# Two-layer transformer: causal attention and mixture-of-experts feed-forward, layer-specific routing

A Trainium2 kernel in raw Bass, and a series of changes to it. Each change is traced through the code, then its result is given.

The kernel runs two transformer layers over four batches of 512 tokens, each with causal attention in 16 steps of four heads, then a routed expert block. One list, `ORDER`, names every stage; PE, ACT, GpSimd and VectorE each walk it and run their part, while the sync queue follows its own sequence of DMAs. Queries and keys are split into three bf16 parts, written to a DRAM scratch and reloaded as stacked matmul operands, with the row maximum in extra rows. PE output rotates through three single PSUM banks read by ACT and two bank pairs read by VectorE, and attention sums go to `pvb`. Counting semaphores, with targets computed from layer, batch and step, order every producer, reader and buffer reuse.

## The inputs

The reference program's inputs, by name, type and shape:

~~~text
L0_attn_x: float32 [4, 512, 128]
L0_attn_W_q: float32 [128, 128]
L0_attn_W_dkv: float32 [128, 32]
L0_attn_W_uk: float32 [32, 128]
L0_attn_W_uv: float32 [32, 128]
L0_attn_W_o: float32 [128, 128]
L0_attn_ln_gamma: float32 [32]
L0_attn_ln_beta: float32 [32]
L0_ffn_Wr: float32 [128, 8]
L0_ffn_br: float32 [8]
L0_ffn_W1: float32 [8, 128, 256]
L0_ffn_b1: float32 [8, 256]
L0_ffn_W2: float32 [8, 256, 128]
L0_ffn_b2: float32 [8, 128]
L0_c: float32 [4, 128]
L0_wmod: float32 [128, 768]
L1_attn_w_attn: float32 [384, 128]
L1_attn_b_attn: float32 [384]
L1_attn_la_attn: float32 [32, 128]
L1_attn_lb_attn: float32 [384, 32]
L1_attn_w_proj: float32 [128, 128]
L1_attn_b_proj: float32 [128]
L1_attn_la_proj: float32 [32, 128]
L1_attn_lb_proj: float32 [128, 32]
L1_ffn_Wr: float32 [128, 8]
L1_ffn_W1: float32 [8, 128, 512]
L1_ffn_b1: float32 [8, 512]
L1_ffn_W2: float32 [8, 512, 128]
L1_ffn_b2: float32 [8, 128]
L1_c: float32 [4, 128]
L1_wmod: float32 [128, 768]
~~~

## The kernel

This version passes the check below. Parts that the changes do not touch are left out, as marked.

~~~python
from contextlib import ExitStack
import numpy as np
import concourse.bass as bass
from concourse import mybir
ALU = mybir.AluOpType
ACT = mybir.ActivationFunctionType
AX = mybir.AxisListType.X
F32 = mybir.dt.float32
BF16 = mybir.dt.bfloat16
U32 = mybir.dt.uint32
LAYERS = 2
B, T, C = 4, 512, 128
P = 128
NI = T // P
NT = B * NI
NH, HD = 16, 8
GH = 4
NG = NH // GH
STEPS = B * NG
LAT = 32
RANK = 32
NE = 8
FC = (2, 4)
CAPACITY = int(T / NE * 1.25)
EPS = 1e-5
SCALE = 1.0 / float(np.sqrt(HD))
FAR = 1e4
MASKED = -1e30
VW = HD + 1
VROW = NH * VW + 32 - VW
Q_PARTS = (0, 1, 0, 1, 0, 2)
K_PARTS = (0, 1, 1, 0, 2, 0)
MAX_ROW = HD * len(Q_PARTS)
HALF = 64
P_SLOTS = 20
W_SLOTS = 4
ST_UNITS = 10
PAIR_UNITS = (((0, 0, 0),), ((0, 1, 0), (0, 3, 384)), ((1, 0, 0),), ((1, 1, 0), (1, 3, 384)),
              ((0, 2, 0), (1, 2, 256)))
PACKS = dict(
    first=(("cT", LAYERS * B, P), ("ident", P, P), ("wmod_first", 2 * C, P)),
    latent=(("wq", 2 * C, P), ("wdkv", LAT, P), ("wuk", 2 * C, LAT), ("wuv", C, LAT), ("lnlat", 2, LAT)),
    rope=(("cosT", T, P), ("sinT", T, P)),
    bits=(("identb", P, P), ("mask_q", P, P), ("mask_k", P, P), ("before", P, P), ("ones", P, P)),
    rest=(("wqkv", 3 * C, P), ("la_attn", C, RANK), ("lb_attn", 3 * C, RANK), ("la_proj", C, RANK),
          ("lb_proj", C, RANK), ("bqk", 2, P), ("bv", C, P), ("bproj", C, 1), ("wo", LAYERS * C, P),
          ("wr", LAYERS * NE, P), ("br", NE, P), ("b1_0", NE * FC[0], P), ("b1_1", NE * FC[1], P),
          ("b2_0", C, NE), ("b2_1", NE, P), ("iota8", NE, P), ("iota_s", CAPACITY, P)))
def build(nc, a, out):
    with ExitStack() as ctx:
        def sb(name, shape, dt=F32):
            return ctx.enter_context(nc.sbuf_tensor(name, shape, dt))
        def sem(name):
            return ctx.enter_context(nc.semaphore(name))
# ... lines 55 to 60 left out
            packs[pack] = sb(pack, [P, sum(n for _, n, _ in items)], BF16 if pack == "bits" else F32)
            at = 0
            for name, n, rows in items:
                loaded[name] = packs[pack][0:rows, at:at + n]
                at += n
        cT, ident, identb = loaded["cT"], loaded["ident"], loaded["identb"]
        mask_q, mask_k = loaded["mask_q"], loaded["mask_k"]
        before, ones = loaded["before"], loaded["ones"]
        cosT, sinT = loaded["cosT"], loaded["sinT"]
        wmod_first = loaded["wmod_first"]
        wq, wuk = (loaded[n].rearrange("p (v c) -> p v c", v=2) for n in ("wq", "wuk"))
        wuv, wdkv, lnlat = loaded["wuv"], loaded["wdkv"], loaded["lnlat"]
        wqkv, bqk, bv, bproj = loaded["wqkv"], loaded["bqk"], loaded["bv"], loaded["bproj"]
# ... lines 74 to 133 left out
        NS = NE * CAPACITY
# ... lines 135 to 141 left out
        bank = [ctx.enter_context(nc.psum_tensor(f"bank{i}", [P, 512], F32)) for i in range(3)]
        pair = [ctx.enter_context(nc.psum_tensor(f"pair{i}", [P, 2, 512], F32)) for i in range(2)]
        pvb = ctx.enter_context(nc.psum_tensor("pvb", [P, 512], F32))
        scr_q = nc.dram_tensor("scr_q", (B, NH, MAX_ROW + 3, T), BF16, kind="Internal").ap()
        scr_k = nc.dram_tensor("scr_k", (B, NH, MAX_ROW, T), BF16, kind="Internal").ap()
        scr_m = nc.dram_tensor("scr_m", (B, NG, 48, P), BF16, kind="Internal").ap()
# ... lines 148 to 161 left out
        ln_xn, h_ready, latn_ready, latT_ready = sem("ln_xn"), sem("h_ready"), sem("latn_ready"), sem("latT_ready")
        rotated, biased, split, v_ready = sem("rotated"), sem("biased"), [sem(f"split_{n}") for n in "qk"], sem("v_ready")
        scr_done = [[sem(f"scr_{n}{b}") for b in range(B)] for n in "qk"]
        op_loaded = [[sem(f"op_loaded{i}_{g}") for g in range(NG)] for i in range(2)]
        reduced, msplit, m_copied = sem("reduced"), sem("msplit"), sem("m_copied")
        m_out, m_in = [sem(f"m_out{g}") for g in range(NG)], [sem(f"m_in{g}") for g in range(NG)]
        weights, pv_done, pv_copied = sem("weights"), sem("pv_done"), sem("pv_copied")
        o_step, oT_ready, gated, x_done = sem("o_step"), sem("oT_ready"), sem("gated"), sem("x_done")
        logits_read, route_step, exp_in, exp_out = sem("logits_read"), sem("route_step"), sem("exp_in"), sem("exp_out")
        gate_ready, gT_ready, acc_step, hidden0 = sem("gate_ready"), sem("gT_ready"), sem("acc_step"), sem("hidden0")
        acc_started = sem("acc_started")
        chosen, pos_ready, gsplit, xsplit = sem("chosen"), sem("pos_ready"), sem("gsplit"), sem("xsplit")
        slots_ready, slotsT_ready = sem("slots_ready"), sem("slotsT_ready")
# ... lines 175 to 177 left out
        REDUCTIONS = (1, 3, 4, 6, 7)
        FIRST_MOD = [(0, 0), (0, 1)]
        OTHER_MOD = [(L, j) for L in range(LAYERS) for j in range(6) if (L, j) not in FIRST_MOD]
# ... lines 181 to 186 left out
        def _(sp):
            xv = a["L0_attn_x"].rearrange("b (i p) c -> b p i c", p=P)
            def load(pack):
                sp.dma_start(packs[pack][:], a[pack]).then_inc(ld[pack], 16)
            load("first")
            sp.dma_start(x[:, 0:NI, :], xv[0]).then_inc(ld_x[0], 16)
            load("latent")
            load("rope")
            sp.dma_start(x[:, NI:2 * NI, :], xv[1]).then_inc(ld_x[1], 16)
            load("bits")
            sp.dma_start(scr_q[:, :, MAX_ROW:, :], a["zeros"]).then_inc(tail_q, 16)
            for par in range(2):
                rows = slice(par * HALF + MAX_ROW, (par + 1) * HALF)
                sp.dma_start(qop[rows], a["tail_q"]).then_inc(tail_q, 16)
            def key_tails(i):
                for par in range(2):
                    rows = slice(par * HALF + MAX_ROW, (par + 1) * HALF)
                    sp.dma_start(kop[rows, i, par::2, :], a["tail_k"]).then_inc(tail_k[i], 16)
            sp.wait_ge(cleared, 1)
            key_tails(0)
            for b in range(2, B):
                sp.dma_start(x[:, b * NI:(b + 1) * NI, :], xv[b]).then_inc(ld_x[b], 16)
            sp.dma_start(wmod, a["wmod"]).then_inc(ld_mod, 16)
            def load_expert(e):
                k = e % W_SLOTS
                if e >= W_SLOTS:
                    sp.wait_ge(y_split, 5 * (e - W_SLOTS + 1))
                sp.dma_start(w1_1[:, k, :], a["L1_ffn_W1"][e]).then_inc(ld_exp[k], 16)
                sp.dma_start(w2_1[:, k], a["L1_ffn_W2"][e].rearrange("(k p) n -> p k n", p=P))\
                  .then_inc(ld_exp[k], 16)
            def write_parts(L, b):
                for n, (scr, blocks) in enumerate(((scr_q, Q_PARTS), (scr_k, K_PARTS))):
                    for part, ready in enumerate((1, 3, 4)):
                        sp.wait_ge(split[n], 4 * (L * B + b) + ready)
                        for r in range(len(blocks)):
                            if blocks[r] == part:
                                sp.dma_start(scr[b, :, r * HD:(r + 1) * HD, :], parts[:, n, part, :])\
                                  .then_inc(scr_done[n][b], 16)
            def load_operands(L, b):
                if L == 0 and b < 2:
                    sp.wait_ge(tail_q, 48)
                    sp.wait_ge(tail_k[b], 32)
                sp.wait_ge(scr_done[0][b], 96 * (L + 1))
                sp.wait_ge(scr_done[1][b], 96 * (L + 1))
                for g in range(NG):
                    gs = L * STEPS + b * NG + g
                    if gs >= 2 * NG:
                        sp.wait_ge(pv_done, gs - 2 * NG + 1)
                    for par in range(2):
                        heads = slice(g * GH + par, (g + 1) * GH, 2)
                        row = par * HALF
                        sp.dma_start(qop[row:row + MAX_ROW + 3, b % 2, 2 * g:2 * g + 2, :],
                                     scr_q[b, heads].rearrange("h r t -> r h t")).then_inc(op_loaded[b % 2][g], 16)
                        sp.dma_start(kop[row:row + MAX_ROW, b % 2, heads, :],
                                     scr_k[b, heads].rearrange("h r t -> r h t")).then_inc(op_loaded[b % 2][g], 16)
            for L in range(LAYERS):
                write_parts(L, 0)
                load_operands(L, 0)
                if L == 0:
                    load("rest")
                    sp.wait_ge(pool_init, 5)
                    key_tails(1)
                write_parts(L, 1)
                load_operands(L, 1)
                if L == 0:
                    sp.dma_start(w1_0, a["L0_ffn_W1"].rearrange("e p n -> p e n")).then_inc(ld_moe, 16)
                    sp.dma_start(w2_0.rearrange("p e k n -> p (e k) n"),
                                 a["L0_ffn_W2"].rearrange("e (k p) n -> p (e k) n", p=P)).then_inc(ld_moe, 16)
                write_parts(L, 2)
                if L == 1:
                    sp.wait_ge(acc_step, B * NE * NI)
                    for e in range(W_SLOTS):
                        load_expert(e)
# ... lines 260 to 265 left out
            for b in range(B):
                sp.wait_ge(x_done, (2 * LAYERS - 1) * B + b + 1)
                sp.dma_start(ov[b], x[:, b * NI:(b + 1) * NI, :]).then_inc(stored, 16)
            sp.wait_ge(stored, 16 * B)
        @block.gpsimd
        def _(pool):
            nc.gpsimd.memset(negh[:], -0.5).then_inc(pool_init, 1)
            nc.gpsimd.memset(onesf[:], 1.0).then_inc(pool_init, 1)
            pool.wait_ge(pool_init, 2)
            def clear(k):
                if k == 0:
                    nc.gpsimd.memset(vaug[:], 1.0).then_inc(pool_init, 1)
                else:
                    nc.gpsimd.memset(kop[:, 1, (k - 1) * 8:k * 8, :], 0.0).then_inc(pool_init, 1)
            def stat(L, half, b):
                n = (2 * L + half) * B + b
                pool.wait_ge(ln_mv, NI * (n + 1))
                nc.gpsimd.tensor_scalar(ve[:, b, :], mv[:, b, :, 1], EPS, None, ALU.add).then_inc(ln_ve, 1)
                pool.wait_ge(ln_ve, n + 1)
                nc.gpsimd.tensor_tensor(rstd[:, b, :], ve[:, b, :], negh[:], ALU.pow).then_inc(ln_rstd, 1)
            def lat(b):
                pool.wait_ge(lat_mv, NI * (b + 1))
                nc.gpsimd.tensor_scalar(lve[:], lmv[:, :, 1], EPS, None, ALU.add).then_inc(lat_ve, 1)
                pool.wait_ge(lat_ve, b + 1)
                nc.gpsimd.tensor_tensor(lrstd[:], lve[:], negh[:], ALU.pow).then_inc(lat_rstd, 1)
            def max_turn(L, s):
                b, g = divmod(s, NG)
                gs = L * STEPS + s
                pool.wait_ge(m_copied, gs + 1)
                pool.dma_start(scr_m[b, g], mT[:, s % 2, :]).then_inc(m_out[g], 16)
                pool.wait_ge(m_out[g], 16 * (L * B + b + 1))
                src = scr_m[b, g].rearrange("(r part k) q -> r part k q", r=2, part=3)
                for par in range(2):
                    row = par * HALF + MAX_ROW
                    pool.dma_start(qop[row:row + 3, b % 2, 2 * g:2 * g + 2, :].rearrange("p j (i q) -> p (j i) q", i=NI),
                                   src[par]).then_inc(m_in[g], 16)
            work = dict(clear=clear, stat=stat, lat=lat, max_turn=max_turn)
            for name, *at in ORDER:
                if name in work:
                    work[name](*at)
        @block.scalar
        def _(act):
            nb = [0]
            def next_bank():
                nb[0] += 1
                act.wait_ge(bank_full, nb[0])
                return bank[(nb[0] - 1) % 3]
            def silus():
                act.wait_ge(ld["first"], 16)
                nc.scalar.activation(silu[:, 0, :], cT[:], ACT.Exp, scale=-1.0).then_inc(act_silu, 1)
            def turn(L, half, b):
                src = next_bank()
                if L == half == b == 0:
# ... lines 319 to 321 left out
                nc.scalar.activation(hT[:, b * T:(b + 1) * T], src[:], ACT.Identity,
                                     scale=modT[:, L, 3 * half + 1, b:b + 1],
                                     bias=modT[:, L, 3 * half, b:b + 1]).then_inc(h_ready, 1)
            def gate_factors(L, half):
                src = next_bank()
                nc.scalar.activation(gates[:, L * B:(L + 1) * B, half, :],
                                     src[:].rearrange("p (b c) -> p b c", b=B), ACT.Copy).then_inc(factors, 1)
            def lat_turn(b):
                src = next_bank()
                act.wait_ge(ld["latent"], 16)
                nc.scalar.activation(latT[:], src[0:LAT, :], ACT.Identity, scale=lnlat[:, 0:1],
                                     bias=lnlat[:, 1:2]).then_inc(latT_ready, 1)
            def bias_qk(b):
                for n in range(2):
                    src = next_bank()
                    act.wait_ge(split[n], 4 * (B + b))
                    nc.scalar.activation(full[:, n, :], src[:], ACT.Identity, bias=bqk[:, n:n + 1])\
                        .then_inc(biased, 1)
            def split_part(L, b, n, k):
                if k % 2:
                    return
                base = 4 * (L * B + b)
                if k == 0:
                    if L == 0:
                        act.wait_ge(rotated, 6 * b + 3 * n + 3)
                    else:
                        act.wait_ge(biased, 2 * b + n + 1)
                    if L * B + b:
                        act.wait_ge(scr_done[n][(b - 1) % B], 96 * (L + (b > 0)))
                    nc.scalar.activation(parts[:, n, 0, :], full[:, n, :], ACT.Copy).then_inc(split[n], 1)
                else:
                    act.wait_ge(split[n], base + 2)
                    nc.scalar.activation(parts[:, n, 1, :], rot[:, n, :], ACT.Copy).then_inc(split[n], 1)
            def scores_k(L, s, u):
                src = next_bank()
                gs = L * STEPS + s
                if u == 0 and gs >= 2:
                    act.wait_ge(pv_done, gs - 1)
                nc.scalar.activation(pw[:, (s % 2) * ST_UNITS + u, :], src[:], ACT.Exp, scale=SCALE)\
                    .then_inc(weights, 1)
# ... lines 362 to 369 left out
            def out_turn(L, b):
                src = next_bank()
                nc.scalar.activation(oT[:], src[:], ACT.Copy).then_inc(oT_ready, 1)
            def weigh_copy(L, s):
                gs = L * STEPS + s
                act.wait_ge(pv_done, gs + 1)
                if gs >= 2:
                    act.wait_ge(o_step, 2 * (gs - 1))
                nc.scalar.activation(oT4[:, gs % 2, :], pvb[:], ACT.Copy).then_inc(pv_copied, 1)
            def route_exp(L, b):
                ts = slice(b * NI, (b + 1) * NI)
                act.wait_ge(exp_in, L * B + b + 1)
                if L == 0:
                    nc.scalar.activation(wk[:, 1, ts], wk[:, 0, ts], ACT.Exp).then_inc(exp_out, 1)
                else:
                    nc.scalar.activation(ex[:, ts, :], lgs[:, ts, :], ACT.Exp).then_inc(exp_out, 1)
# ... lines 386 to 393 left out
            def dispatch(b, k):
                src = next_bank()
                nc.scalar.activation(bufT[:, k * 4:(k + 1) * 4, b, :],
                                     src[:, 0:4 * CAPACITY].rearrange("p (e n) -> p e n", e=4), ACT.Identity,
                                     scale=modT[:, 1, 4, b:b + 1], bias=modT[:, 1, 3, b:b + 1])\
                    .then_inc(buf_ready, 1)
            def slots_turn(b, i):
                src = next_bank()
                nc.scalar.activation(slotsT[b][:, :, i * P:(i + 1) * P],
                                     src[0:CAPACITY, :].bitcast(BF16).rearrange("p (e n) -> p e n", e=NE),
                                     ACT.Copy).then_inc(slotsT_ready, 1)
            def expert_hidden(e):
                for f in range(FC[1]):
                    src = next_bank()
                    nc.scalar.activation(hid1[:, e % 2, f, :], src[:, 0:B * CAPACITY], ACT.Relu,
                                         bias=b1[1][:, e, f:f + 1]).then_inc(hidden1, 1)
            def expert_out(e):
                src = next_bank()
                nc.scalar.activation(oT4[:, e % 2, 0:B * CAPACITY], src[:, 0:B * CAPACITY], ACT.Identity,
                                     bias=b2_1[:, e:e + 1]).then_inc(yT_ready, 1)
# ... lines 414 to 420 left out
        def _(pe):
# ... lines 422 to 424 left out
            def next_pair(*reader):
                n = np_[0] % 2
                np_[0] += 1
                if pair_read[n]:
                    pe.wait_ge(*pair_read[n])
                pair_read[n] = reader
                return pair[n]
            def next_bank(*reader):
                n = nb[0] % 3
                nb[0] += 1
                if bank_read[n]:
                    pe.wait_ge(*bank_read[n])
                bank_read[n] = reader
                return bank[n]
# ... lines 439 to 458 left out
            def low_rank():
                pe.wait_ge(ld["rest"], 16)
                u = next_pair(updated, 2)
                mm(u[:, 0, 0:3 * C], la_attn[:], lb_attn[:], start=True, stop=True)
                mm(u[:, 1, 0:C], la_proj[:], lb_proj[:], start=True, stop=True).then_inc(pair_full, 1)
# ... lines 464 to 479 left out
            def rotate_q(b):
                u = next_pair(rotated, 6 * b + 2)
                for v in range(2):
                    last = mm(u[:, v, :], wq[:, v, :], hT[:, b * T:(b + 1) * T], start=True, stop=True)
                last.then_inc(pair_full, 1)
            def lat_turn(b):
                dst = next_bank(latT_ready, b + 1)
                pe.wait_ge(latn_ready, NI * (b + 1))
                for i in range(NI):
                    last = nc.tensor.transpose(dst[0:LAT, i * P:(i + 1) * P], latn[:, i, :], ident[:])
                last.then_inc(bank_full, 1)
            def rotate_k(b):
                u = next_pair(rotated, 6 * b + 5)
                pe.wait_ge(latT_ready, b + 1)
                for v in range(2):
                    last = mm(u[:, v, :], wuk[:, v, :], latT[:], start=True, stop=True)
                last.then_inc(pair_full, 1)
# ... lines 497 to 514 left out
            def scores_q(L, s, k):
                b, g = divmod(s, NG)
                if L == s == k == 0:
                    pe.wait_ge(ld["bits"], 16)
                if k == 0:
                    pe.wait_ge(op_loaded[b % 2][g], 64 * (L * 2 + b // 2 + 1))
# ... lines 521 to 532 left out
                last.then_inc(pair_full, 1)
            def max_turn(L, s):
                dst = next_bank(m_copied, L * STEPS + s + 1)
                pe.wait_ge(msplit, 4 * (L * STEPS + s + 1))
                tb = dst[0:48, :].bitcast(BF16)[:, 0:P]
                nc.tensor.transpose(tb, mparts[:, s % 2].rearrange("p a b c -> p (a b c)"), identb[:])\
                    .then_inc(bank_full, 1)
            def scores_k(L, s, k):
                b, g = divmod(s, NG)
                if k == 0:
                    pe.wait_ge(m_in[g], 32 * (L * B + b + 1))
                dst = next_bank(weights, ST_UNITS * (L * STEPS + s) + k + 1)
                pr, k2 = divmod(k, 5)
                for hh, j, c0 in PAIR_UNITS[k2]:
                    head = g * GH + 2 * pr + hh
                    n = T - j * P
                    mm(dst[:, c0:c0 + n], kop[:, b % 2, head, j * P:(j + 1) * P],
                       qop[:, b % 2, head // 2, j * P:T], start=True, stop=False)
                    last = mm(dst[:, c0:c0 + P], identb[:], mask_k[:], start=False, stop=True)
                last.then_inc(bank_full, 1)
            def weigh(L, s):
                b, g = divmod(s, NG)
                gs = L * STEPS + s
                if g == 0:
                    pe.wait_ge(v_ready, NI * (L * B + b + 1))
                if gs >= 1:
                    pe.wait_ge(pv_copied, gs)
                pe.wait_ge(weights, ST_UNITS * (gs + 1))
                where = {}
                for pr in range(2):
                    for k2, unit in enumerate(PAIR_UNITS):
                        for hh, j, c0 in unit:
                            where[2 * pr + hh, j] = ((s % 2) * ST_UNITS + 5 * pr + k2, c0)
                for j in range(NI):
                    for h in range(GH):
                        slot, c0 = where[h, j]
                        col = (g * GH + h) * VW
                        last = mm(pvb[32 * h:32 * h + 32, j * P:T], vaug[:, b * NI + j, col:col + 32],
                                  pw[:, slot, c0:c0 + T - j * P], start=(j == 0), stop=(j == NI - 1))
                last.then_inc(pv_done, 1)
            def normalise(L, s):
                gs = L * STEPS + s
                u = next_pair(o_step, 2 * (gs + 1))
                pe.wait_ge(pv_copied, gs + 1)
                for i in range(NI):
                    last = nc.tensor.transpose(u[:, 0, i * P:(i + 1) * P], oT4[:, gs % 2, i * P:(i + 1) * P],
                                               ident[:])
                last.then_inc(pair_full, 1)
            def out_turn(L, b):
                dst = next_bank(oT_ready, L * B + b + 1)
                pe.wait_ge(o_step, 2 * (L * STEPS + (b + 1) * NG))
                for i in range(NI):
                    last = nc.tensor.transpose(dst[:, i * P:(i + 1) * P], o_nat[:, b % 2, i, :], ident[:])
                last.then_inc(bank_full, 1)
            def project(L, b):
                u = next_pair(gated, 2 * L * B + b + 1)
                pe.wait_ge(oT_ready, L * B + b + 1)
# ... lines 590 to 604 left out
            def gate_turn(b):
                u = next_pair(gT_ready, b + 1)
                pe.wait_ge(gate_ready, b + 1)
                for i in range(NI):
                    last = nc.tensor.transpose(u[0:NE, 0, i * P:(i + 1) * P], gate[:, b * NI + i, :], ident[:])
                last.then_inc(pair_full, 1)
            def acc_start(b):
                u = next_pair(acc_started, b + 1)
                pe.wait_ge(gT_ready, b + 1)
                for i in range(NI):
                    last = mm(u[:, 0, i * C:(i + 1) * C], gT[:, i * P:(i + 1) * P], b2_0[:], start=True, stop=True)
                last.then_inc(pair_full, 1)
# ... lines 617 to 642 left out
            def dispatch(b, k):
                dst = next_bank(buf_ready, 2 * b + k + 1)
                pe.wait_ge(xsplit, 4 * (b + 1))
                pe.wait_ge(slots_ready, NI * (b + 1))
                rows = parts[:, b % 2].rearrange("p n (i c) -> p n i c", i=NI)
                for i in range(NI):
                    for part in range(3):
                        last = mm(dst[:, 0:4 * CAPACITY], rows[:, part, i, :], slots[b % 2][:, i, 4 * k:4 * k + 4, :],
                                  start=(i + part == 0), stop=(i == NI - 1 and part == 2))
                last.then_inc(bank_full, 1)
            def slots_turn(b, i):
                dst = next_bank(slotsT_ready, NI * b + i + 1)
                tb = dst[0:CAPACITY, :].bitcast(BF16)
                for e in range(NE):
                    last = nc.tensor.transpose(tb[:, e * P:(e + 1) * P], slots[b % 2][:, i, e, :], identb[:])
                last.then_inc(bank_full, 1)
# ... lines 659 to 717 left out
        def _(v):
            V = nc.vector
            npair = [0]
            def next_pair():
                n = npair[0]
                npair[0] += 1
                v.wait_ge(pair_full, n + 1)
                return pair[n % 2]
            def tiles_of(b):
                return slice(b * NI, (b + 1) * NI)
# ... lines 728 to 757 left out
            def clear_first():
                V.memset(kop[:, 0, :, :], 0.0).then_inc(cleared, 1)
# ... lines 760 to 766 left out
            def stat(L, half, b):
# ... lines 768 to 775 left out
                for i in range(NI):
                    v.wait_ge(ln_stat, NI * n + i + 1)
                    V.bn_aggr(mv[:, b, i, :], stats[:, b, i, :]).then_inc(ln_mv, 1)
            def norm(L, half, b):
                n = (2 * L + half) * B + b
                v.wait_ge(ln_mv, NI * (n + 1))
                v.wait_ge(ln_rstd, n + 1)
                for i in range(NI):
                    t = b * NI + i
                    V.tensor_scalar(xn[:, t, :], x[:, t, :], mv[:, b, i, 0:1], rstd[:, b, i:i + 1],
                                    ALU.subtract, ALU.mult).then_inc(ln_xn, 1)
            def lat(b):
                u = next_pair()
                if b:
# ... lines 790 to 795 left out
                for i in range(NI):
                    v.wait_ge(lat_stat, NI * b + i + 1)
                    V.bn_aggr(lmv[:, i, :], lstats[:, i, :]).then_inc(lat_mv, 1)
            def lat_norm(b):
                v.wait_ge(lat_mv, NI * (b + 1))
                v.wait_ge(lat_rstd, b + 1)
                if b:
                    v.wait_ge(latT_ready, b)
                for i in range(NI):
                    V.tensor_scalar(latn[:, i, :], latc[:, i, :], lmv[:, i, 0:1], lrstd[:, i:i + 1],
                                    ALU.subtract, ALU.mult).then_inc(latn_ready, 1)
            def split_part(L, b, n, k):
                if k % 2 == 0:
                    return
                base = 4 * (L * B + b)
                v.wait_ge(split[n], base + k)
                if k == 1:
                    V.tensor_tensor(rot[:, n, :], full[:, n, :], parts[:, n, 0, :], ALU.subtract).then_inc(split[n], 1)
                else:
                    V.tensor_tensor(parts[:, n, 2, :], rot[:, n, :], parts[:, n, 1, :], ALU.subtract)\
                        .then_inc(split[n], 1)
            def rotate(b, n):
                u = next_pair()
                done = 6 * b + 3 * n
                if b:
                    v.wait_ge(split[n], 4 * b)
                if b == n == 0:
                    v.wait_ge(ld["rope"], 16)
                V.tensor_tensor(full[:, n, :], u[:, 0, :], cosT[:], ALU.mult).then_inc(rotated, 1)
                V.tensor_tensor(rot[:, n, :], u[:, 1, :], sinT[:], ALU.mult).then_inc(rotated, 1)
                v.wait_ge(rotated, done + 2)
                V.tensor_tensor(full[:, n, :], full[:, n, :], rot[:, n, :], ALU.add).then_inc(rotated, 1)
            def rotate_q(b):
                rotate(b, 0)
            def rotate_k(b):
                rotate(b, 1)
            def values(L, b):
                u = next_pair()
                if L * B + b == 0:
                    v.wait_ge(pool_init, 3)
                dst = vaug[:, tiles_of(b), 0:NH * VW].rearrange("p i (h k) -> p i h k", k=VW)[:, :, :, 0:HD]
                src = u[:, 0, :].rearrange("p (i h k) -> p i h k", i=NI, h=NH)
# ... lines 838 to 894 left out
            def project(L, b):
                residual(next_pair()[:, 0, :].rearrange("p (i c) -> p i c", i=NI), L, 0, b)
# ... lines 897 to 915 left out
            def r(ins):
                nroute[0] += 1
                ins.then_inc(route_step, 1)
                v.wait_ge(route_step, nroute[0])
            def bc(col):
                return col.unsqueeze(2).to_broadcast([P, NI, NE])
# ... lines 922 to 955 left out
            def gate_turn(b):
                u = next_pair()
                if b:
                    v.wait_ge(acc_started, b)
                V.tensor_copy(gT[:], u[0:NE, 0, :]).then_inc(gT_ready, 1)
            def acc_start(b):
                u = next_pair()
                V.tensor_copy(acc[:, tiles_of(b), :], u[:, 0, :].rearrange("p (t c) -> p t c", t=NI))\
                    .then_inc(acc_started, 1)
            def position(b):
                u = next_pair()
                v.wait_ge(chosen, 2 * (b + 1))
                V.tensor_tensor(pos[:, tiles_of(b)], u[:, 0, 0:NI * NE].rearrange("p (t e) -> p t e", e=NE),
                                away[:, tiles_of(b)], ALU.add).then_inc(pos_ready, 1)
# ... lines 970 to 982 left out
            def gate_residual(b):
                v.wait_ge(acc_step, NI * NE * (b + 1))
                residual(acc[:, tiles_of(b), :], 0, 1, b)
            def split_gates(b):
                ts = tiles_of(b)
                v.wait_ge(gate_ready, B + b + 1)
# ... lines 989 to 991 left out
                v.wait_ge(gsplit, 4 * b + 1)
                V.tensor_tensor(gres[:], gate[:, ts], gparts[:, ts, :, 0], ALU.subtract).then_inc(gsplit, 1)
                v.wait_ge(gsplit, 4 * b + 2)
                V.tensor_copy(gparts[:, ts, :, 1], gres[:]).then_inc(gsplit, 1)
                v.wait_ge(gsplit, 4 * b + 3)
                V.tensor_tensor(gparts[:, ts, :, 2], gres[:], gparts[:, ts, :, 1], ALU.subtract)\
                    .then_inc(gsplit, 1)
            def split_rows(b):
                v.wait_ge(ln_xn, NI * (3 * B + b + 1))
                if b < 2:
                    v.wait_ge(scr_done[b][B - 1], 96 * LAYERS)
                    v.wait_ge(split[b], 4 * LAYERS * B)
                else:
                    v.wait_ge(buf_ready, 2 * (b - 1))
# ... lines 1006 to 1009 left out
                v.wait_ge(xsplit, 4 * b + 1)
                V.tensor_tensor(res, src, dst[:, 0, :], ALU.subtract).then_inc(xsplit, 1)
                v.wait_ge(xsplit, 4 * b + 2)
                V.tensor_copy(dst[:, 1, :], res).then_inc(xsplit, 1)
                v.wait_ge(xsplit, 4 * b + 3)
                V.tensor_tensor(dst[:, 2, :], res, dst[:, 1, :], ALU.subtract).then_inc(xsplit, 1)
            def fill_slots(b):
                v.wait_ge(pos_ready, b + 1)
                if b == 0:
                    v.wait_ge(pv_done, STEPS + (B - 1) * NG)
                elif b > 1:
                    v.wait_ge(slot_w_ready, b - 1)
                for i in range(NI):
                    V.tensor_tensor(slots[b % 2][:, i], iota_s[:].unsqueeze(1).to_broadcast([P, NE, CAPACITY]),
                                    pos[:, b * NI + i, :].unsqueeze(2).to_broadcast([P, NE, CAPACITY]),
                                    ALU.is_equal).then_inc(slots_ready, 1)
            def slot_weights(b):
                u = next_pair()
                V.tensor_reduce(slot_w[0:CAPACITY, :, b], u[0:CAPACITY, 0, 0:3 * NE].rearrange("p (e k) -> p e k", e=NE),
                                AX, ALU.add).then_inc(slot_w_ready, 1)
            def expert_turn(e):
                v.wait_ge(y_turned, e + 1)
                if e == 0:
# ... lines 1033 to 1043 left out
                v.wait_ge(y_split, 5 * e + 2)
                V.tensor_tensor(res, y, dst[:, 0, :], ALU.subtract).then_inc(y_split, 1)
                v.wait_ge(y_split, 5 * e + 3)
                V.tensor_copy(dst[:, 1, :], res).then_inc(y_split, 1)
                v.wait_ge(y_split, 5 * e + 4)
                V.tensor_tensor(dst[:, 2, :], res, dst[:, 1, :], ALU.subtract).then_inc(y_split, 1)
            def finish(b):
                v.wait_ge(summed, b + 1)
                residual(pair[b // 2][:, b % 2, :].rearrange("p (i c) -> p i c", i=NI), 1, 1, b)
# ... lines 1053 to 1059 left out
            for name, *at in ORDER:
                if name in work:
                    work[name](*at)
def with_extras(base, extras):
    out, k = [], 0
    for n, stage in enumerate(base):
        out.append(stage)
        upto = len(extras) * (n + 1) // len(base)
        out += extras[k:upto]
        k = upto
    return out
SPACE = ("space",)
def norm_stages(L, half, b):
    return [("stat", L, half, b), SPACE, ("norm", L, half, b), SPACE, ("turn", L, half, b)]
def split_stages(L, b, n):
    return [("split_part", L, b, n, k) for k in range(4)]
def input_stages(L, b):
    if L == 0:
        queries, keys = split_stages(L, b, 0), split_stages(L, b, 1)
        return [("lat", b), ("lat_norm", b), ("rotate_q", b), ("lat_turn", b)] + queries + \
               [("rotate_k", b)] + keys + [("values", L, b)]
    queries, keys = split_stages(L, b, 0), split_stages(L, b, 1)
    return [("bias_qk", b)] + [stage for two in zip(queries, keys) for stage in two] + [("values", L, b)]
def routing_stages(L, b):
    out = norm_stages(L, 1, b) + [("logits", L, b), ("route_exp", L, b), ("route", L, b)]
    return out + ([("gate_turn", b), ("acc_start", b)] if L == 0 else [("position", b)])
LEAD = 3
def attention_step(L, s, extras):
    base = []
    later = {0: 0, 2: 1, 4: 2, 6: 3, 8: 4}
    for u in range(ST_UNITS):
        base.append(("scores_k", L, s, u))
        if u in later and s + LEAD < STEPS:
            base.append(("scores_q", L, s + LEAD, later[u]))
        if u == 3 and s + LEAD - 1 < STEPS:
            base.append(("max_turn", L, s + LEAD - 1))
        if s and u == 3:
            base.append(("weigh", L, s - 1))
        if s and u == 4:
            base.append(("weigh_copy", L, s - 1))
        if s and u == 7:
            base.append(("normalise", L, s - 1))
    return with_extras(base, extras)
def first_scores(L):
    out = []
    for s in range(LEAD):
        out += [("scores_q", L, s, k) for k in range(5)]
        if s:
            out.append(("max_turn", L, s - 1))
    return out
def attention_stages(L, more):
    out = []
    pending = []
    for s in range(STEPS):
        extras = list(more.get(s, []))
        b, r = divmod(s, NG)
        if b:
            done = routing_stages(L, b - 1)
            extras = {0: [], 1: [("out_turn", L, b - 1), ("project", L, b - 1)] + done[:2], 2: done[2:7],
                      3: done[7:]}[r] + extras
        out += attention_step(L, s, extras)
    return out
def tail_stages(L):
    return ([("weigh", L, STEPS - 1), ("weigh_copy", L, STEPS - 1)],
            [("normalise", L, STEPS - 1), ("out_turn", L, B - 1), ("project", L, B - 1)] + routing_stages(L, B - 1))
def order():
    n = [norm_stages(0, 0, b) for b in range(B)]
    out = [("silus",)] + n[0][:1] + [("modulation", 0), ("clear", 0)] + n[0][1:] + n[1][:1] + [("clear_first",)]
    one, two = input_stages(0, 0), input_stages(0, 1)
    out += one[:9] + n[1][1:3] + one[9:] + n[1][3:] + [("clear", 1)] + two[:3] + [("clear", 2)]
    factors = [("modulation", 1)] + [("gate_factors", L, half) for L in range(LAYERS) for half in range(2)]
    out += with_extras(first_scores(0), two[3:] + n[2] + n[3] + factors + [("low_rank",)])
    out += attention_stages(0, {0: input_stages(0, 2)[:7], 1: input_stages(0, 2)[7:],
                                4: input_stages(0, 3)[:7], 5: input_stages(0, 3)[7:]})
    now, tail = tail_stages(0)
    out += now
    groups = []
    for b in range(B):
        for e in range(NE):
            nth = b * NE + e
            if nth == 0:
                groups.append([("hidden", 0)])
            groups.append(([("hidden", nth + 1)] if nth + 1 < B * NE else []) + [("outputs", nth)])
    flat = groups[0]
    g = groups[1:]
    later = [[("gate_residual", b)] + norm_stages(1, 0, b) + input_stages(1, b) for b in range(B)]
    flat += sum(with_extras(g[0:NE], [[t] for t in tail]), [])
    flat += sum(with_extras(g[NE:2 * NE], [[t] for t in later[0]]), [])
    first = first_scores(1)
    cut = len(first) // 2
    flat += sum(with_extras(g[2 * NE:3 * NE], [[t] for t in with_extras(first[:cut], later[1])]), [])
    flat += sum(with_extras(g[3 * NE:], [[t] for t in with_extras(first[cut:], later[2])]), [])
    out += flat
    def prepare(b):
        return [("split_gates", b), ("split_rows", b), ("fill_slots", b)]
    def dispatch(b):
        return [("dispatch", b, 0), ("dispatch", b, 1)] + [("slots_turn", b, i) for i in range(NI)] + \
               [("slot_weights", b)]
    out += attention_stages(1, {0: later[3][:6], 1: later[3][6:11], 2: later[3][11:],
                                13: prepare(0)[:2], 14: prepare(0)[2:] + prepare(1)[:2], 15: prepare(1)[2:]})
    now, tail = tail_stages(1)
    two, three = prepare(2), prepare(3)
    extras = tail[:4] + two[:1] + tail[4:6] + two[1:2] + tail[6:9] + two[2:] + tail[9:] + three[:1]
    out += now + with_extras(dispatch(0) + dispatch(1), extras)
    out += with_extras(dispatch(2), three[1:]) + dispatch(3)
    out += [("expert_hidden", 0), ("expert_out", 0), ("expert_hidden", 1)]
    for e in range(NE):
        out.append(("expert_turn", e))
        if e + 1 < NE:
            out.append(("expert_out", e + 1))
        if e + 2 < NE:
            out.append(("expert_hidden", e + 2))
        out.append(("combine", e))
    return out + [("finish", b) for b in range(B)]
ORDER = order()
def kernel(**inputs):
    import ml_dtypes
    import concourse.bacc as bacc
    from concourse.bass_utils import run_bass_kernel_spmd
# ... lines 1179 to 1182 left out
    swap = np.arange(C).reshape(NH, 2, HD // 2)[:, ::-1].reshape(C)
    def beside(*parts):
        return np.concatenate(parts, 1)
    items = dict(
# ... lines 1187 to 1196 left out
    for L in range(LAYERS):
        items[f"b1_{L}"] = ins[f"L{L}_ffn_b1"].reshape(NE, FC[L], P).transpose(2, 0, 1).reshape(P, NE * FC[L])
    row, col = np.arange(P)[:, None], np.arange(P)[None, :]
    items["ident"] = np.eye(P, dtype=f32)
    items["identb"] = np.eye(P, dtype=f32).astype(bf)
    items["mask_q"] = np.where(col > row, MASKED, 0).astype(bf)
    items["mask_k"] = np.where(row > col, MASKED, 0).astype(bf)
    items["before"] = (row < col).astype(bf)
    items["ones"] = np.ones((P, P), bf)
    items["iota8"] = np.repeat(np.arange(NE, dtype=f32)[None], P, 0)
    items["iota_s"] = np.repeat(np.arange(CAPACITY, dtype=f32)[None], P, 0)
    half = HD // 2
    inv_freq = (f32(1.0) / f32(10000.0) ** (np.arange(half, dtype=f32) / f32(half))).astype(f32)
    angles = (inv_freq[:, None] * np.arange(T, dtype=f32)[None]).astype(f32)
    cos, sin = np.cos(angles), np.sin(angles)
    items["cosT"] = np.tile(cos, (C // half, 1)).astype(f32)
    items["sinT"] = np.tile(np.concatenate([-sin, sin]), (NH, 1)).astype(f32)
# ... lines 1214 to 1225 left out
    aps = {k: nc.dram_tensor(f"in_{k}", x.shape, mybir.dt.from_np(x.dtype), kind="ExternalInput").ap()
           for k, x in arrays.items()}
    out = nc.dram_tensor("out_0", (B, T, C), F32, kind="ExternalOutput").ap()
# ... lines 1229 to 1232 left out
~~~

## The check

Each version is built for the chip and then run in the instruction-level simulator with its race detector on. The run must end, and the outputs must be finite and agree with the reference within bounds. A version can fail by a data race (a PSUM bank conflict among them), a semaphore race, a deadlock, NaN or inf, wrong values, a read of memory that it has not written, or a refusal by the build. The simulator fills memory that was never written with NaN and refuses most reads of bytes that still belong to an earlier tile.

## Change 1, to the kernel above

~~~diff
--- before.py
+++ after.py
@@ -215,13 +215,11 @@
                 sp.dma_start(w2_1[:, k], a["L1_ffn_W2"][e].rearrange("(k p) n -> p k n", p=P))\
                   .then_inc(ld_exp[k], 16)
             def write_parts(L, b):
-                for n, (scr, blocks) in enumerate(((scr_q, Q_PARTS), (scr_k, K_PARTS))):
-                    for part, ready in enumerate((1, 3, 4)):
-                        sp.wait_ge(split[n], 4 * (L * B + b) + ready)
-                        for r in range(len(blocks)):
-                            if blocks[r] == part:
-                                sp.dma_start(scr[b, :, r * HD:(r + 1) * HD, :], parts[:, n, part, :])\
-                                  .then_inc(scr_done[n][b], 16)
+                for n, (scr, order_) in enumerate(((scr_q, Q_PARTS), (scr_k, K_PARTS))):
+                    sp.wait_ge(split[n], 4 * (L * B + b + 1))
+                    for r, part in enumerate(order_):
+                        sp.dma_start(scr[b, :, r * HD:(r + 1) * HD, :], parts[:, n, part, :])\
+                          .then_inc(scr_done[n][b], 16)
             def load_operands(L, b):
                 if L == 0 and b < 2:
                     sp.wait_ge(tail_q, 48)
~~~

`write_parts` now waits once per operand for the whole split and then issues the six DMAs in row order, instead of waiting separately for each part. Two things are to be checked: whether `split[n]` at `4 * (L * B + b + 1)` implies that all three slices of `parts[:, n]` are written, and whether that count can be reached without any DMA that the sync queue issues after the wait.

Each batch and operand has four `split_part` stages. ACT writes `parts[:, n, 0, :]`; VectorE waits `base + 1` and writes `rot`; ACT waits `base + 2` and writes `parts[:, n, 1, :]`; VectorE waits `base + 3` and writes `parts[:, n, 2, :]`. Each adds one, so `4 * (L * B + b + 1)`, which is `base + 4`, stands only after all three slices. The six DMAs add 96, as `load_operands` expects per layer.

ACT's `k == 0` stage waits on `scr_done[n][(b - 1) % B]`, the previous batch's DMAs, which an earlier `write_parts` issued on the same queue. Stages 1 to 3 wait on `split[n]` alone. The old loop also ended each operand at `base + 4`, so the only DMAs now behind that wait are those of parts 0 and 1 of the same operand.

Their completions are awaited by `load_operands`, by the next batch's `k == 0` and by `split_rows`. All three follow `k == 3` of this batch, so the wait closes no circle, and the next overwrite of `parts` still waits for all six DMAs.

Verdict: it passes the check.

Result: the version passed the check.

## Change 2, to the kernel above

~~~diff
--- before.py
+++ after.py
@@ -1016,7 +1016,7 @@
             def fill_slots(b):
                 v.wait_ge(pos_ready, b + 1)
                 if b == 0:
-                    v.wait_ge(pv_done, STEPS + (B - 1) * NG)
+                    v.wait_ge(pv_done, LAYERS * STEPS)
                 elif b > 1:
                     v.wait_ge(slot_w_ready, b - 1)
                 for i in range(NI):
@@ -1068,16 +1068,15 @@
         out += extras[k:upto]
         k = upto
     return out
-SPACE = ("space",)
 def norm_stages(L, half, b):
-    return [("stat", L, half, b), SPACE, ("norm", L, half, b), SPACE, ("turn", L, half, b)]
+    return [("stat", L, half, b), ("norm", L, half, b), ("turn", L, half, b)]
 def split_stages(L, b, n):
     return [("split_part", L, b, n, k) for k in range(4)]
 def input_stages(L, b):
     if L == 0:
         queries, keys = split_stages(L, b, 0), split_stages(L, b, 1)
-        return [("lat", b), ("lat_norm", b), ("rotate_q", b), ("lat_turn", b)] + queries + \
-               [("rotate_k", b)] + keys + [("values", L, b)]
+        return [("lat", b), ("lat_norm", b), ("rotate_q", b), ("lat_turn", b)] + queries[:2] + \
+               [("rotate_k", b)] + queries[2:] + keys + [("values", L, b)]
     queries, keys = split_stages(L, b, 0), split_stages(L, b, 1)
     return [("bias_qk", b)] + [stage for two in zip(queries, keys) for stage in two] + [("values", L, b)]
 def routing_stages(L, b):
@@ -1115,20 +1114,24 @@
         b, r = divmod(s, NG)
         if b:
             done = routing_stages(L, b - 1)
-            extras = {0: [], 1: [("out_turn", L, b - 1), ("project", L, b - 1)] + done[:2], 2: done[2:7],
-                      3: done[7:]}[r] + extras
+            extras += {0: [], 1: [("out_turn", L, b - 1)], 2: [("project", L, b - 1)] + done[:1],
+                       3: done[1:4]}[r]
+        if r == 0 and b > 1:
+            extras = routing_stages(L, b - 2)[4:] + extras
         out += attention_step(L, s, extras)
     return out
 def tail_stages(L):
+    last = routing_stages(L, B - 1)
     return ([("weigh", L, STEPS - 1), ("weigh_copy", L, STEPS - 1)],
-            [("normalise", L, STEPS - 1), ("out_turn", L, B - 1), ("project", L, B - 1)] + routing_stages(L, B - 1))
+            routing_stages(L, B - 2)[4:] + [("normalise", L, STEPS - 1), ("out_turn", L, B - 1),
+                                            ("project", L, B - 1)] + last)
 def order():
     n = [norm_stages(0, 0, b) for b in range(B)]
     out = [("silus",)] + n[0][:1] + [("modulation", 0), ("clear", 0)] + n[0][1:] + n[1][:1] + [("clear_first",)]
     one, two = input_stages(0, 0), input_stages(0, 1)
-    out += one[:9] + n[1][1:3] + one[9:] + n[1][3:] + [("clear", 1)] + two[:3] + [("clear", 2)]
+    out += one[:7] + n[1][1:] + one[7:9] + [("clear", 1)] + one[9:] + two[:2] + [("clear", 2)]
     factors = [("modulation", 1)] + [("gate_factors", L, half) for L in range(LAYERS) for half in range(2)]
-    out += with_extras(first_scores(0), two[3:] + n[2] + n[3] + factors + [("low_rank",)])
+    out += with_extras(first_scores(0), two[2:] + n[2] + n[3] + factors + [("low_rank",)])
     out += attention_stages(0, {0: input_stages(0, 2)[:7], 1: input_stages(0, 2)[7:],
                                 4: input_stages(0, 3)[:7], 5: input_stages(0, 3)[7:]})
     now, tail = tail_stages(0)
@@ -1147,21 +1150,17 @@
     flat += sum(with_extras(g[NE:2 * NE], [[t] for t in later[0]]), [])
     first = first_scores(1)
     cut = len(first) // 2
-    flat += sum(with_extras(g[2 * NE:3 * NE], [[t] for t in with_extras(first[:cut], later[1])]), [])
-    flat += sum(with_extras(g[3 * NE:], [[t] for t in with_extras(first[cut:], later[2])]), [])
+    flat += sum(with_extras(g[2 * NE:3 * NE], [[t] for t in later[1] + first[:cut]]), [])
+    flat += sum(with_extras(g[3 * NE:], [[t] for t in later[2] + first[cut:]]), [])
     out += flat
-    def prepare(b):
-        return [("split_gates", b), ("split_rows", b), ("fill_slots", b)]
+    out += attention_stages(1, {0: later[3][:5], 1: later[3][5:10], 2: later[3][10:]})
+    now, tail = tail_stages(1)
     def dispatch(b):
-        return [("dispatch", b, 0), ("dispatch", b, 1)] + [("slots_turn", b, i) for i in range(NI)] + \
-               [("slot_weights", b)]
-    out += attention_stages(1, {0: later[3][:6], 1: later[3][6:11], 2: later[3][11:],
-                                13: prepare(0)[:2], 14: prepare(0)[2:] + prepare(1)[:2], 15: prepare(1)[2:]})
-    now, tail = tail_stages(1)
-    two, three = prepare(2), prepare(3)
-    extras = tail[:4] + two[:1] + tail[4:6] + two[1:2] + tail[6:9] + two[2:] + tail[9:] + three[:1]
-    out += now + with_extras(dispatch(0) + dispatch(1), extras)
-    out += with_extras(dispatch(2), three[1:]) + dispatch(3)
+        return [("split_gates", b), ("split_rows", b), ("fill_slots", b), ("dispatch", b, 0), ("dispatch", b, 1)] + \
+               [("slots_turn", b, i) for i in range(NI)] + [("slot_weights", b)]
+    out += with_extras(now + dispatch(0) + dispatch(1), tail[:-len(routing_stages(1, B - 1)) + 3])
+    out += with_extras(dispatch(2), tail[-len(routing_stages(1, B - 1)) + 3:])
+    out += dispatch(3)
     out += [("expert_hidden", 0), ("expert_out", 0), ("expert_hidden", 1)]
     for e in range(NE):
         out.append(("expert_turn", e))
~~~

The stage order is rebuilt: `SPACE` goes, routing is spread over later steps, `prepare` is folded into `dispatch`, and `fill_slots` waits for all of `pv_done`. Two things are to be checked: whether the new slices of `routing_stages` and `input_stages` place every stage once and after its producers, and whether `dispatch` stages mixed with the attention tail can meet their waits and reuse buffers only after their last readers.

`routing_stages` now has `stat`, `norm`, `turn`, `logits` as entries 0 to 3. For batch `b - 1`, step `r` = 2 emits `done[:1]` and `r` = 3 emits `done[1:4]`. Entries 4 onward follow at steps 8 and 12 for batches 0 and 1 and in `tail_stages` for batch 2; batch 3 is whole in `last`. Each stage stands once, and no two batches' routing interleaves. The 14 entries of `one` are cut at 7 and 9, those of `two` at 2, those of `later[3]` at 5 and 10, without gap. `rotate_k` uses index 1 of `full` and `rot`, the query split index 0.

PE, ACT, GpSimd and VectorE walk one `ORDER`. `now` holds the 32nd `weigh`, ahead of `fill_slots(0)`. `tail[:-4]`, before `dispatch(2)`, holds batch 3's `norm`; `tail[-4:]`, before `dispatch(3)`, holds its `route` and `position`.

For reuse, `split_rows` waits for `scr_done` at 192 and `split` at 32, then for `buf_ready` at 2 and 4; `fill_slots` waits for `slot_w_ready` at 1 and 2, behind every reader of that slot.

Verdict: it passes the check.

Result: the version passed the check.

## Change 3, to the kernel above

This one passes the check and is taken as given; a later change starts from it.

~~~diff
--- before.py
+++ after.py
@@ -299,7 +299,18 @@
                     row = par * HALF + MAX_ROW
                     pool.dma_start(qop[row:row + 3, b % 2, 2 * g:2 * g + 2, :].rearrange("p j (i q) -> p (j i) q", i=NI),
                                    src[par]).then_inc(m_in[g], 16)
-            work = dict(clear=clear, stat=stat, lat=lat, max_turn=max_turn)
+            def split_part(L, b, n, k):
+                if k % 2 == 0 or n == 0 or b == 0:
+                    return
+                base = 4 * (L * B + b)
+                pool.wait_ge(split[n], base + k)
+                if k == 1:
+                    nc.gpsimd.tensor_tensor(rot[:, n, :], full[:, n, :], parts[:, n, 0, :], ALU.subtract)\
+                        .then_inc(split[n], 1)
+                else:
+                    nc.gpsimd.tensor_tensor(parts[:, n, 2, :], rot[:, n, :], parts[:, n, 1, :], ALU.subtract)\
+                        .then_inc(split[n], 1)
+            work = dict(clear=clear, stat=stat, lat=lat, max_turn=max_turn, split_part=split_part)
             for name, *at in ORDER:
                 if name in work:
                     work[name](*at)
@@ -805,7 +816,7 @@
                     V.tensor_scalar(latn[:, i, :], latc[:, i, :], lmv[:, i, 0:1], lrstd[:, i:i + 1],
                                     ALU.subtract, ALU.mult).then_inc(latn_ready, 1)
             def split_part(L, b, n, k):
-                if k % 2 == 0:
+                if k % 2 == 0 or n == 1 and b > 0:
                     return
                 base = 4 * (L * B + b)
                 v.wait_ge(split[n], base + k)
@@ -1164,11 +1175,12 @@
     out += with_extras(dispatch(2), three[1:]) + dispatch(3)
     out += [("expert_hidden", 0), ("expert_out", 0), ("expert_hidden", 1)]
     for e in range(NE):
-        out.append(("expert_turn", e))
         if e + 1 < NE:
-            out.append(("expert_out", e + 1))
+            out += [("expert_turn", e), ("expert_out", e + 1)]
         if e + 2 < NE:
             out.append(("expert_hidden", e + 2))
+        if e == NE - 2:
+            out.append(("expert_turn", NE - 1))
         out.append(("combine", e))
     return out + [("finish", b) for b in range(B)]
 ORDER = order()
~~~

## Change 4, on top of change 3

~~~diff
--- before.py
+++ after.py
@@ -1131,8 +1131,10 @@
         out += attention_step(L, s, extras)
     return out
 def tail_stages(L):
+    last = routing_stages(L, B - 1)
     return ([("weigh", L, STEPS - 1), ("weigh_copy", L, STEPS - 1)],
-            [("normalise", L, STEPS - 1), ("out_turn", L, B - 1), ("project", L, B - 1)] + routing_stages(L, B - 1))
+            routing_stages(L, B - 2)[4:] + [("normalise", L, STEPS - 1), ("out_turn", L, B - 1),
+                                            ("project", L, B - 1)] + last)
 def order():
     n = [norm_stages(0, 0, b) for b in range(B)]
     out = [("silus",)] + n[0][:1] + [("modulation", 0), ("clear", 0)] + n[0][1:] + n[1][:1] + [("clear_first",)]
~~~

The tail of each layer's attention now begins with `routing_stages(L, B - 2)[4:]`, before the last `normalise`, `out_turn`, `project` and routing stages. Two things are to be checked: whether PE, ACT, GpSimd and VectorE reach every wait with the count it expects when these stages are added to those `attention_stages` emits, and whether the `tail` slices in `order` keep `split_rows` behind the `norm` it needs.

`attention_stages` is as in the version it starts from: with `b` = 3 the extras are `done[:2]`, `done[2:7]` and `done[7:]` of `routing_stages(L, 2)`, all ten entries in layer 0. The new front of `tail_stages` names entries 4 to 9 once more, and the four engines walk them again with the same arguments, so every wait value computed from the arguments is the same.

First comes `("turn", 0, 1, 2)`. PE reads `xn` of batch 2 behind `ln_xn` at 28, which is `NI` times 7 and was reached before the first `turn`. By now `acc_start(2)` is in VectorE's queue, copying the bias sums into `acc`, which by its declaration in the lines left out occupies the storage of `xn`. It signals `acc_started`, so a met `ln_xn` leaves that write and PE's transposes unordered.

In `order`, `split_rows(2)` still follows batch 2's `norm` in the attention steps, and `split_rows(3)` in `three[1:]` follows all of `tail`. A further fault stands later: the extra `gate_turn` lifts `gT_ready` to 4 before batch 3's copy, releasing `acc_start(3)` early. `turn` precedes it.

Verdict: it fails with a data race.

Result: the version failed with a data race.

~~~text
RaceCondition: Single-core race (core 0)
READ(xn) without proper synchronization with prior op WRITE(xn) which is DVE instruction #477, but this READ is only synchronized with DVE instructions through #476.
Prior Instruction I-8351 : DVE TensorCopy wait:S[pair_full]>=126 out=[dt.float32@xn_set+1024:[[2048, 128], [1, 512]]] in=[dt.float32@pair1_set:[[1024, 128], [1, 512]]]  update:S[acc_started]++1
Current Instruction I-4026 :  PE Matmult wait:S[ln_xn]>=28 out=[dt.float32@bank0_set:[[512, 128], [1, 128]]] in=[dt.float32@first_set+8:[[392, 128], [1, 128]], dt.float32@xn_set+1024:[[2048, 128], [1, 128]]] start_tensor_calc=True stop_tensor_calc=True is_transpose=True tile_size=(128, 128) tile_position=(0, 0) 
~~~

## Change 5, on top of change 2

~~~diff
--- before.py
+++ after.py
@@ -198,15 +198,15 @@
             for par in range(2):
                 rows = slice(par * HALF + MAX_ROW, (par + 1) * HALF)
                 sp.dma_start(qop[rows], a["tail_q"]).then_inc(tail_q, 16)
-            def key_tails(i):
+            for i in range(2):
+                sp.wait_ge(*((cleared, 1), (pool_init, 5))[i])
                 for par in range(2):
                     rows = slice(par * HALF + MAX_ROW, (par + 1) * HALF)
                     sp.dma_start(kop[rows, i, par::2, :], a["tail_k"]).then_inc(tail_k[i], 16)
-            sp.wait_ge(cleared, 1)
-            key_tails(0)
-            for b in range(2, B):
-                sp.dma_start(x[:, b * NI:(b + 1) * NI, :], xv[b]).then_inc(ld_x[b], 16)
-            sp.dma_start(wmod, a["wmod"]).then_inc(ld_mod, 16)
+                if i == 0:
+                    for b in range(2, B):
+                        sp.dma_start(x[:, b * NI:(b + 1) * NI, :], xv[b]).then_inc(ld_x[b], 16)
+                    sp.dma_start(wmod, a["wmod"]).then_inc(ld_mod, 16)
             def load_expert(e):
                 k = e % W_SLOTS
                 if e >= W_SLOTS:
@@ -215,13 +215,11 @@
                 sp.dma_start(w2_1[:, k], a["L1_ffn_W2"][e].rearrange("(k p) n -> p k n", p=P))\
                   .then_inc(ld_exp[k], 16)
             def write_parts(L, b):
-                for n, (scr, blocks) in enumerate(((scr_q, Q_PARTS), (scr_k, K_PARTS))):
-                    for part, ready in enumerate((1, 3, 4)):
-                        sp.wait_ge(split[n], 4 * (L * B + b) + ready)
-                        for r in range(len(blocks)):
-                            if blocks[r] == part:
-                                sp.dma_start(scr[b, :, r * HD:(r + 1) * HD, :], parts[:, n, part, :])\
-                                  .then_inc(scr_done[n][b], 16)
+                for n, (scr, order_) in enumerate(((scr_q, Q_PARTS), (scr_k, K_PARTS))):
+                    sp.wait_ge(split[n], 4 * (L * B + b + 1))
+                    for r, part in enumerate(order_):
+                        sp.dma_start(scr[b, :, r * HD:(r + 1) * HD, :], parts[:, n, part, :])\
+                          .then_inc(scr_done[n][b], 16)
             def load_operands(L, b):
                 if L == 0 and b < 2:
                     sp.wait_ge(tail_q, 48)
@@ -244,8 +242,6 @@
                 load_operands(L, 0)
                 if L == 0:
                     load("rest")
-                    sp.wait_ge(pool_init, 5)
-                    key_tails(1)
                 write_parts(L, 1)
                 load_operands(L, 1)
                 if L == 0:
@@ -1074,9 +1070,8 @@
     return [("split_part", L, b, n, k) for k in range(4)]
 def input_stages(L, b):
     if L == 0:
-        queries, keys = split_stages(L, b, 0), split_stages(L, b, 1)
-        return [("lat", b), ("lat_norm", b), ("rotate_q", b), ("lat_turn", b)] + queries[:2] + \
-               [("rotate_k", b)] + queries[2:] + keys + [("values", L, b)]
+        return [("lat", b), ("rotate_q", b), ("lat_norm", b)] + split_stages(L, b, 0) + \
+               [("lat_turn", b), ("rotate_k", b)] + split_stages(L, b, 1) + [("values", L, b)]
     queries, keys = split_stages(L, b, 0), split_stages(L, b, 1)
     return [("bias_qk", b)] + [stage for two in zip(queries, keys) for stage in two] + [("values", L, b)]
 def routing_stages(L, b):
@@ -1127,11 +1122,11 @@
                                             ("project", L, B - 1)] + last)
 def order():
     n = [norm_stages(0, 0, b) for b in range(B)]
-    out = [("silus",)] + n[0][:1] + [("modulation", 0), ("clear", 0)] + n[0][1:] + n[1][:1] + [("clear_first",)]
+    out = [("silus",)] + n[0][:1] + [("modulation", 0), ("clear", 0)] + n[0][1:] + [("clear_first",)]
     one, two = input_stages(0, 0), input_stages(0, 1)
-    out += one[:7] + n[1][1:] + one[7:9] + [("clear", 1)] + one[9:] + two[:2] + [("clear", 2)]
+    out += one[:2] + n[1][:1] + one[2:7] + n[1][1:] + one[7:9] + [("clear", 1), ("clear", 2)] + one[9:] + two[:3]
     factors = [("modulation", 1)] + [("gate_factors", L, half) for L in range(LAYERS) for half in range(2)]
-    out += with_extras(first_scores(0), two[2:] + n[2] + n[3] + factors + [("low_rank",)])
+    out += with_extras(first_scores(0), two[3:] + n[2] + n[3] + factors + [("low_rank",)])
     out += attention_stages(0, {0: input_stages(0, 2)[:7], 1: input_stages(0, 2)[7:],
                                 4: input_stages(0, 3)[:7], 5: input_stages(0, 3)[7:]})
     now, tail = tail_stages(0)
~~~

Both key-tail loads now stand ahead of the first `write_parts`, which now waits for a whole split, and layer 0's input stages put `rotate_q` before `lat_norm` and `lat_turn` after the query split. Two things are to be checked: whether `pool_init` reaches 5 without any DMA queued behind that wait, and whether the new order still meets every wait on `latn_ready`, `latT_ready`, `rotated` and `split`.

`pool_init` counts two memsets and `clear` 0, 1 and 2, five in all. Ahead of `("clear", 2)` GpSimd's other stages are `stat` for batches 0 and 1 and `lat(0)`, waiting on `ln_mv` at 4 and 8 and `lat_mv` at 4. These rest on `x` of batches 0 and 1 and the packs `first`, `latent` and `rope`, loaded at the head of the sync queue; `x` of batches 2 and 3 and `wmod` are issued under `i == 0`, before the wait for 5. The first stage to wait on `scr_done` is batch 1's split, after `clear` 2. Each `tail_k[i]` gets 32.

Per batch, `lat_norm` brings `latn_ready` to `NI * (b + 1)` before `lat_turn`, and `lat_turn` brings `latT_ready` to `b + 1` before `rotate_k`. `lat_norm(b)` waits `latT_ready` at `b`, from the earlier batch. `rotated` reaches `6 * b + 3`, then `6 * b + 6`, as both splits expect.

`write_parts` waits for `base + 4`, whose own `split_part` stages wait directly on no scratch DMAs but the previous batch's, issued earlier. Cuts of `one` at 2, 7, 9 and `two` at 3 lose nothing.

Verdict: it passes the check.

Result: the version passed the check.
